# A change to a kernel

A Trainium2 kernel in raw Bass. Each change is traced through the code before it is run; then its result is given, and at the end why.

## The inputs

From the reference program:

~~~python
kernel_name = 'mk_adj_ffn_d1_adj_r2_f8a32e'
_drawn_inputs = setup_inputs
def setup_inputs(seed: int=0):
    np.random.seed(seed)
    _w = jnp.asarray
    def _rec_inputs():
        import jax
        import jax.numpy as jnp
        _gk = jax.random.key(seed)
        x = -0.0005207 + 1.001 * jax.random.normal(jax.random.fold_in(_gk, 1), (2048, 128), jnp.float32)
        _a = jax.random.bernoulli(jax.random.fold_in(_gk, 2), 0.00390625, (2048, 2048))
        _a = jnp.logical_or(_a, jnp.swapaxes(_a, -1, -2))
        _a = jnp.logical_or(_a, jnp.eye(2048, dtype=bool))
        _af = _a.astype(jnp.float32)
        _af = _af * jax.random.uniform(jax.random.fold_in(_gk, 3), (2048, 2048), jnp.float32, 0.05, 1)
        adj = _af
        return (x, adj)
    x, adj = _rec_inputs()
    def _L0_gnn_setup():
        import jax, jax.numpy as jnp
        import numpy as np
        key = jax.random.key(seed)
        k1, k2, k3, k4 = jax.random.split(key, 4)
        N, F_in, F_out = (4096, 128, 128)
        x = jax.random.normal(k1, (N, F_in), dtype=jnp.float32)
        adj = jax.random.uniform(k2, (N, N), dtype=jnp.float32)
        lim = 1.0 / np.sqrt(F_in)
        W = jax.random.uniform(k3, (F_out, F_in), dtype=jnp.float32, minval=-lim, maxval=lim)
        b = jax.random.uniform(k4, (F_out,), dtype=jnp.float32, minval=-lim, maxval=lim)
        return {'x': x, 'adj': adj, 'W': W, 'b': b}
    _L0_gnn_all = _L0_gnn_setup()
    _L0_gnn_in = {k: v for k, v in _L0_gnn_all.items() if k in ('W', 'b')}
    del _L0_gnn_all
    def _L0_ffn_setup():
        import jax, jax.numpy as jnp
        import numpy as np
        D_MODEL = 128
        N_EXPERTS = 16
        HIDDEN = 256
        SCALE = 0.02
        key = jax.random.key(seed)
        ks = jax.random.split(key, 5)
        x = jax.random.normal(ks[0], (4, 4096, D_MODEL), dtype=jnp.float32)
        gate_w = jax.random.normal(ks[1], (D_MODEL, N_EXPERTS), dtype=jnp.float32) * SCALE
        gate_b = jnp.zeros((N_EXPERTS,), dtype=jnp.float32)
        w1 = jax.random.normal(ks[2], (N_EXPERTS, D_MODEL, HIDDEN), dtype=jnp.float32) * SCALE
        w2 = jax.random.normal(ks[3], (N_EXPERTS, D_MODEL, HIDDEN), dtype=jnp.float32) * SCALE
        w3 = jax.random.normal(ks[4], (N_EXPERTS, HIDDEN, D_MODEL), dtype=jnp.float32) * SCALE
        return {'x': x, 'gate_w': gate_w, 'gate_b': gate_b, 'w1': w1, 'w2': w2, 'w3': w3}
    _L0_ffn_all = _L0_ffn_setup()
    _L0_ffn_in = {k: v for k, v in _L0_ffn_all.items() if k in ('gate_w', 'gate_b', 'w1', 'w2', 'w3')}
    del _L0_ffn_all
    return {'x': x, 'adj': adj, 'L0_gnn_W': _L0_gnn_in['W'], 'L0_gnn_b': _L0_gnn_in['b'], 'L0_ffn_gate_w': _L0_ffn_in['gate_w'], 'L0_ffn_gate_b': _L0_ffn_in['gate_b'], 'L0_ffn_w1': _L0_ffn_in['w1'], 'L0_ffn_w2': _L0_ffn_in['w2'], 'L0_ffn_w3': _L0_ffn_in['w3']}
def setup_inputs(seed=0):
    import zlib
    import numpy as np
    out = dict(_drawn_inputs(seed))
    spreads = {'L0_ffn_gate_b': (0.0, 0.8)}
    factors = {'L0_ffn_gate_w': 8.0, 'L0_ffn_w1': 8.0, 'L0_ffn_w2': 8.0, 'L0_ffn_w3': 8.0}
    for name, (base, spread) in spreads.items():
        noise = np.random.default_rng([zlib.crc32(name.encode()), seed]).standard_normal(out[name].shape)
        drawn = base * np.exp(spread * noise) if base else spread * noise
        out[name] = jnp.asarray(drawn.astype(out[name].dtype))
    for name, factor in factors.items():
        out[name] = (out[name] * factor).astype(out[name].dtype)
    return out
~~~

## The kernel

This version passes the check below. Parts that the changes do not touch are left out, as marked.

~~~python
from contextlib import ExitStack
from itertools import count
import numpy as np
import concourse.bass as bass
from concourse import mybir
F32 = mybir.dt.float32
BF16 = mybir.dt.bfloat16
I32 = mybir.dt.int32
U32 = mybir.dt.uint32
ALU = mybir.AluOpType
ACT = mybir.ActivationFunctionType
AX_X = mybir.AxisListType.X
P = 128
BANK = 512
EPS = 1e-5
def graph_moe(nc, x, adj, w_gnn, b_gnn, gate_w, gate_b, w1, w2, w3, out):
    N, D = x.shape
    E, _, HID = w1.shape
    NT = N // P
    TOPK = 2
    RING = 4
    EAGER = BANK // P
    NPAIR = NT // 2
    XG = BANK // D
    NXG = NT // XG
    BLOCKS = BANK // P
    GROUPS = NT // BLOCKS
    HALF = N // 2
    HC = HID // P
    REGION = P + N
    NULL_ROW = E * REGION
    SLOTS = TOPK * N
    NTILE = SLOTS // P + E - 1
    ROW = D + 2
    NTP = NTILE + 1
    assert D == P and HC == 2 and 2 * HID == BANK and NT % RING == 0 and EAGER == RING
    with ExitStack() as ctx:
        def sb(name, shape, dtype=F32):
            return ctx.enter_context(nc.sbuf_tensor(name, shape, dtype))
        def sem(name):
            return ctx.enter_context(nc.semaphore(name))
        x_sorted = nc.dram_tensor("x_sorted", [NULL_ROW + P, ROW], F32, kind="Internal").ap()
        y_tokens = nc.dram_tensor("y_tokens", [SLOTS, D], F32, kind="Internal").ap()
        adjT = sb("adjT", [P, NT * N])
        a_rows = sb("a_rows", [P, RING, N])
        folded = sb("folded", [P, 2, HALF])
# ... lines 47 to 57 left out
        before = sb("before", [P, P], BF16)
# ... lines 59 to 73 left out
        row_sum = sb("row_sum", [P, NT])
# ... lines 75 to 110 left out
        WROW = BANK + HID
# ... lines 112 to 116 left out
        def over(shape, pattern=None, **sizes):
            nonlocal used
            n = int(np.prod(shape))
            part = late[:, used:used + n]
            used += n
            return part.rearrange(pattern, **sizes) if pattern else part
        acc_sb = over([2, 2, P], "p (c t n) -> p c t n", c=2, t=2)
        rows = over([2, 2, TOPK, ROW], "p (c t k n) -> p c t k n", c=2, t=2, k=TOPK)
# ... lines 125 to 132 left out
        bank = [ctx.enter_context(nc.psum_tensor(f"bank{i}", [P, BANK], F32)) for i in range(8)]
# ... lines 134 to 136 left out
        par_loaded = sem("par_loaded")
        a_loaded = [sem(f"a_loaded{i}") for i in range(RING)]
        x_stat = sem("x_stat")
        x_var_ready = sem("x_var_ready")
# ... lines 141 to 148 left out
        transposed = sem("transposed")
        copied = sem("copied")
        fold_done = sem("fold_done")
        row_step = sem("row_step")
        root_ready = sem("root_ready")
        scale_step = sem("scale_step")
        eager_done = sem("eager_done")
        acc_done = sem("acc_done")
        acc_copied = sem("acc_copied")
        back_psum = sem("back_psum")
        mix_step = sem("mix_step")
        var_ready = sem("var_ready")
        rstd_ready = sem("rstd_ready")
        rows_ready = sem("rows_ready")
        dest_ready = sem("dest_ready")
        rowsT_psum = sem("rowsT_psum")
        rowsT_ready = sem("rowsT_ready")
        logits_psum = sem("logits_psum")
        gap_ready = sem("gap_ready")
        e_ready = sem("e_ready")
        pick_step = sem("pick_step")
        member_ready = sem("member_ready")
        members_ready = sem("members_ready")
        rank_psum = sem("rank_psum")
        gate_step = sem("gate_step")
        slot_ready = sem("slot_ready")
        rows_sent = [sem(f"rows_sent{i}") for i in range(2)]
# ... lines 176 to 197 left out
        NCONST = 14
        serial = count()
        LAG = 3
        FULL = NTILE - LAG
        assert FULL % RING == 0
        def load_values(eng, first, n, most):
            regs = [eng.alloc_register(f"{eng.engine}_entry{i}_{next(serial)}") for i in range(n)]
            eng.load(regs, table[0:1, bass.ds(first, n)])
            return [eng.snap(reg, min_val=0, max_val=most) for reg in regs]
        def steps(eng, step, load_weight_columns=None):
            load = load_weight_columns or (lambda first, n: None)
            head = LAG + RING
            v = load(0, head - 1)
# ... lines 211 to 217 left out
            v = load(NTILE - LAG, LAG)
            for i in range(LAG):
                s = NTILE + i
                step(s, s % RING, s // RING, range(i + 1, LAG + 1), lambda n: v[i + LAG - n])
        block = ctx.enter_context(nc.Block())
        @block.sync
        def _(sp):
            x_v = x.rearrange("(i p) d -> p i d", p=P)
            for g in range(NXG):
                part = slice(g * XG, (g + 1) * XG)
                sp.dma_start(x_mid[:, part], x_v[:, part]).then_inc(x_loaded[g], 16)
            def load_rows(k, u):
                sp.dma_start(a_rows[:, u, :], adj[bass.ds(k * P, P), :]).then_inc(a_loaded[u], 16)
            for u in range(RING):
                load_rows(u, u)
            with sp.Fori(0, NT // RING - 1) as r:
                for u in range(RING):
                    sp.wait_ge(transposed, (RING * r + u + 1) * GROUPS)
                    sp.wait_ge(fold_done, RING * r + u + 1)
                    load_rows(RING * r + u + RING, u)
            sp.wait_ge(consts, NCONST)
            for e in range(E + 1):
                sp.dma_start(x_sorted[e * REGION:e * REGION + P, :], pad[:]).then_inc(pads_sent, 16)
            sp.wait_ge(eager_done, 1)
            sp.wait_ge(acc_done, 1)
            w_v = w_all.rearrange("p (e n) -> p e n", e=E)
            sp.dma_start(w_v[:, :, 0:HID], w1.rearrange("e d h -> d e h")).then_inc(w_loaded, 16)
            sp.dma_start(w_v[:, :, HID:BANK], w2.rearrange("e d h -> d e h")).then_inc(w_loaded, 16)
            for c in range(HC):
                sp.dma_start(w_v[:, :, BANK + c * D:BANK + (c + 1) * D],
                             w3[:, c * P:(c + 1) * P, :].rearrange("e h d -> h e d")).then_inc(w_loaded, 16)
            for i in range(2):
                sp.wait_ge(rows_sent[i], 16 * 2 * TOPK * NPAIR // 2)
            sp.wait_ge(pads_sent, 16 * (E + 1))
            sp.wait_ge(table_ready, 1)
            def load_tile(first, u):
                sp.dma_start(xg[:, u, :], x_sorted[bass.ds(first, P), :]).then_inc(xg_loaded[u], 16)
            first = load_values(sp, 0, RING, NULL_ROW)
            for t in range(RING):
                load_tile(first[t], t)
            rounds = NTILE // RING
            with sp.Fori(0, rounds - 1) as r:
                first = load_values(sp, RING * r + RING, RING, NULL_ROW)
                for u in range(RING):
                    sp.wait_ge(meta_ready, RING * r + u + 1)
                    load_tile(first[u], u)
            first = load_values(sp, RING * rounds, NTILE - RING * rounds, NULL_ROW)
            for t in range(RING * rounds, NTILE):
                sp.wait_ge(meta_ready, t - RING + 1)
                load_tile(first[t % RING], t % RING)
            for u in range(RING):
                sp.wait_ge(y_sent[u], 16 * len(range(u, NTILE, RING)))
            z_dram = y_tokens.rearrange("(i p k) d -> p i (k d)", p=P, k=TOPK)
            for q in range(RING):
                part = slice(q * NT // RING, (q + 1) * NT // RING)
                sp.dma_start(z_buf[:, part].rearrange("p i k d -> p i (k d)"), z_dram[:, part]).then_inc(z_loaded[q], 16)
            out_v = out.rearrange("(i p) d -> p i d", p=P)
            for q in range(RING):
                part = slice(q * NT // RING, (q + 1) * NT // RING)
                sp.wait_ge(out_ready, q + 1)
                sp.dma_start(out_v[:, part], x_mid[:, part]).then_inc(out_sent, 16)
            sp.wait_ge(out_sent, 16 * RING)
        @block.gpsimd
        def _(pool):
# ... lines 282 to 293 left out
            nc.gpsimd.memset(zeros_e[:], 0.0).then_inc(consts, 1)
            exact = dict(allow_small_or_imprecise_dtypes=True)
            nc.gpsimd.iota(iota_e[:], pattern=[[1, E]], base=0, channel_multiplier=0, **exact).then_inc(consts, 1)
            nc.gpsimd.iota(region_row[:], pattern=[[REGION, E]], base=P, channel_multiplier=0, **exact).then_inc(consts, 1)
# ... lines 298 to 301 left out
            nc.gpsimd.iota(pad[:, D + 1:ROW].bitcast(I32), pattern=[[0, 1]], base=SLOTS, channel_multiplier=0).then_inc(consts, 1)
            def x_root(g):
                pool.wait_ge(x_var_ready, g + 1)
                part = slice(g * XG, (g + 1) * XG)
                nc.gpsimd.tensor_tensor(x_rstd[:, part], x_var[:, part], minus_half[:, part],
                                        ALU.pow).then_inc(x_rstd_ready, 1)
            def fold(k, u, q, first=False):
                pool.wait_ge(a_loaded[u], 16 * (q + 1))
                if not first:
                    pool.wait_ge(row_step, 3 * (k - 1) - 2)
                nc.gpsimd.tensor_tensor(folded[:, u % 2, :], a_rows[:, u, 0:HALF], a_rows[:, u, HALF:N],
                                        ALU.add).then_inc(fold_done, 1)
            def take_root(k):
                pool.wait_ge(row_step, 3 * k + 3)
                nc.gpsimd.tensor_tensor(root[:, bass.ds(k, 1)], degree[:, bass.ds(k, 1)],
                                        minus_half[:, 0:1], ALU.pow).then_inc(root_ready, 1)
            pool.wait_ge(consts, 2)
            x_root(0)
            x_root(1)
            for k in range(RING):
                fold(k, k, 0, first=k < 2)
                if k == 0:
                    x_root(2)
                    x_root(3)
                else:
                    take_root(k - 1)
            with pool.Fori(0, NT // RING - 1) as r:
                for u in range(RING):
                    fold(RING * r + (RING + u), u, r + 1)
                    take_root(RING * r + (RING + u - 1))
            take_root(NT - 1)
            def pair_root(c):
                pool.wait_ge(var_ready, c + 1)
                nc.gpsimd.tensor_tensor(rstd[:], var[:], minus_half[:, 0:2], ALU.pow).then_inc(rstd_ready, 1)
            def send_rows(c, u):
                pool.wait_ge(slot_ready, c + 1)
                pool.wait_ge(dest_ready, c + 1)
                for t in range(2):
                    for k in range(TOPK):
                        nc.gpsimd.indirect_dma_start(
                            x_sorted, bass.IndirectOffsetOnAxis(ap=slot[:, u, k, t:t + 1], axis=0),
                            rows[:, u, t, k, :], None).then_inc(rows_sent[u], 16)
            pair_root(0)
            for c in range(NPAIR):
                if c + 1 < NPAIR:
                    pair_root(c + 1)
                send_rows(c, c % 2)
# ... lines 349 to 355 left out
        def _(pe):
            pe.wait_ge(consts, 3)
            pe.wait_ge(par_loaded, 16 * 4)
            nc.tensor.transpose(bank[4][:, 0:P], w_nat[:], ident[:])
            nc.tensor.matmul(bank[4][:, P:P + D], ones_row[:], b_row[:], start=True, stop=True).then_inc(wb_psum, 1)
            def support_transpose(g):
                pe.wait_ge(xn_ready, (g + 1) * XG)
                if g >= 2:
                    pe.wait_ge(xnt_ready, g - 1)
                for i in range(XG):
                    mm = nc.tensor.transpose(bank[5 + g % 2][:, i * P:(i + 1) * P], support[:, g * XG + i, :], ident[:])
                mm.then_inc(xnt_psum, 1)
            def support_product(g):
                pe.wait_ge(xnt_ready, g + 1)
                if g == 0:
                    pe.wait_ge(wb_ready, 2)
                else:
                    pe.wait_ge(sup_ready, g)
                for i in range(XG):
                    mm = nc.tensor.matmul(bank[7][:, i * D:(i + 1) * D], xn_t[:, g % 2, i * P:(i + 1) * P], w_t[:],
                                          start=True, stop=True)
                mm.then_inc(sup_psum, 1)
            blocks = adjT[:].rearrange("p (i j n) -> p i j n", i=NT, j=NT)
            def transpose_rows(k, u, q, first=False):
                pe.wait_ge(a_loaded[u], 16 * (q + 1))
                for g in range(GROUPS):
                    if not first:
                        pe.wait_ge(copied, (k - 1) * GROUPS + g + 1)
                    for j in range(BLOCKS):
                        at = (g * BLOCKS + j) * P
                        mm = nc.tensor.transpose(bank[g][:, j * P:(j + 1) * P], a_rows[:, u, at:at + P], ident[:])
                    mm.then_inc(transposed, 1)
            def eager(j, u, start=False, stop=False):
                pe.wait_ge(scale_step, 3 * j + 2)
                mm = nc.tensor.matmul(bank[4][:], scaled_now[:, u, :], blocks[:, 0:EAGER, j, :],
                                      start=start, stop=stop)
                if stop:
                    mm.then_inc(eager_done, 1)
            def eager_at(j, u):
                pe.wait_ge(scale_step, 3 * j + 2)
                v = adjT[:, 0:EAGER * N].rearrange("p (i m) -> p i m", i=EAGER)
                nc.tensor.matmul(bank[4][:], scaled_now[:, u, :], v[:, :, bass.ds(j * P, P)],
                                 start=False, stop=False)
            support_transpose(0)
            for k in range(RING):
                transpose_rows(k, k, 0, first=k == 0)
                if k + 1 < NXG:
                    support_transpose(k + 1)
                support_product(k)
            pe.wait_ge(copied, RING * GROUPS)
            for j in range(RING - 1):
                eager(j, j, start=j == 0)
            with pe.Fori(0, NT // RING - 1) as r:
                for u in range(RING):
                    transpose_rows(RING * r + (RING + u), u, r + 1)
                    eager_at(RING * r + (RING + u - 1), (u - 1) % RING)
            eager(NT - 1, RING - 1, stop=True)
            def gather(c, lo, hi):
                acc = bank[c % 2]
                if lo == 0 and c >= 4:
                    pe.wait_ge(acc_copied, c - 1)
                for j in range(lo, hi):
                    mm = nc.tensor.matmul(acc[:, 0:2 * P], scaled[:, j, :], blocks[:, 2 * c:2 * c + 2, j, :],
                                          start=j == 0, stop=j == NT - 1)
                if hi == NT:
                    mm.then_inc(acc_done, 1)
            def back(c):
                pe.wait_ge(acc_copied, c + 1)
                for t in range(2):
                    mm = nc.tensor.transpose(bank[2][:, t * P:(t + 1) * P], acc_sb[:, c % 2, t, :], ident[:])
                mm.then_inc(back_psum, 1)
            def turn_rows(c):
                pe.wait_ge(rows_ready, c + 1)
                for t in range(2):
                    mm = nc.tensor.transpose(bank[3][:, t * P:(t + 1) * P], rows[:, c % 2, t, 0, 0:D], ident[:])
                mm.then_inc(rowsT_psum, 1)
            def logits(c):
                pe.wait_ge(rowsT_ready, c + 1)
                for t in range(2):
                    o = bank[5][:, t * E:(t + 1) * E]
                    nc.tensor.matmul(o, xT2[:, c % 2, t, :], gate_sb[:], start=True, stop=False)
                    mm = nc.tensor.matmul(o, ones_row[:], gate_b_row[:], start=False, stop=True)
                mm.then_inc(logits_psum, 1)
            def ranks(c):
                pe.wait_ge(member_ready, c + 1)
                if c:
                    pe.wait_ge(members_ready, 2 * c)
                for t in range(2):
                    o = bank[6][:, t * E:(t + 1) * E]
                    nc.tensor.matmul(o, ones_row[:], region_row[:], start=True, stop=False)
                    nc.tensor.matmul(o, ones[:], members[:, c % 2, :], start=False, stop=False)
                    if t:
                        nc.tensor.matmul(o, ones[:], member[:, c % 2, 0, :], start=False, stop=False)
                    mm = nc.tensor.matmul(o, before[:], member[:, c % 2, t, :], start=False, stop=True)
                mm.then_inc(rank_psum, 1)
            pe.wait_ge(scale_step, 3 * NT)
            pe.wait_ge(consts, NCONST)
            back(0)
            gather(2, 0, 4)
            turn_rows(0)
            gather(2, 4, 6)
            logits(0)
            gather(2, 6, 8)
            back(1)
            ranks(0)
            gather(2, 8, 12)
            turn_rows(1)
            gather(2, 12, 14)
            logits(1)
            gather(2, 14, 16)
            for c in range(2, NPAIR - 1):
                back(c)
                ranks(c - 1)
                gather(c + 1, 0, 7)
                turn_rows(c)
                gather(c + 1, 7, 11)
                logits(c)
                gather(c + 1, 11, NT)
            back(NPAIR - 1)
            ranks(NPAIR - 2)
            turn_rows(NPAIR - 1)
            logits(NPAIR - 1)
            ranks(NPAIR - 1)
            pe.wait_ge(members_ready, 2 * NPAIR)
            nc.tensor.matmul(bank[4][0:NTP, 0:E], ones[:, 0:NTP], members[:, NPAIR % 2, :],
                             start=True, stop=True).then_inc(count_psum, 1)
            pe.wait_ge(tab_step, 14)
            for n in range(2):
                mm = nc.tensor.matmul(bank[7][0:1, n * NTP:(n + 1) * NTP], table_col[:, n:n + 1],
                                      ident[0:NTP, 0:NTP], start=True, stop=True)
            mm.then_inc(tab_psum, 1)
            pe.wait_ge(table_ready, 1)
            pe.wait_ge(w_loaded, 16 * 4)
            def step(s, u, q, stages, at):
                if 0 in stages:
                    pe.wait_ge(xg_loaded[u], 16 * (q + 1))
                    nc.tensor.transpose(bank[u % 2][:, 0:P], xg[:, u, 0:D], ident[:]).then_inc(xgT_psum, 1)
                if 1 in stages:
                    v = (u - 1) % 2
                    pe.wait_ge(xgT_ready, s)
                    nc.tensor.matmul(bank[2 + v][:], xgT[:, v, :], w_all[:, bass.ds(at(1), BANK)],
                                     start=True, stop=True).then_inc(h_psum, 1)
                if 2 in stages:
                    v = u % 2
                    pe.wait_ge(hid_ready, s - 1)
                    for c in range(HC):
                        mm = nc.tensor.transpose(bank[4 + v][:, c * P:(c + 1) * P], hid[:, v, c * P:(c + 1) * P],
                                                 ident[:])
                    mm.then_inc(hidT_psum, 1)
                if 3 in stages:
                    v = (u - 3) % 2
                    pe.wait_ge(hidT_ready, s - 2)
                    if 2 not in stages:
                        pe.wait_ge(y_ready, s - 4)
                    for c in range(HC):
                        mm = nc.tensor.matmul(bank[6 + v][:, 0:D], hidT[:, v, c * P:(c + 1) * P],
                                              w_all[:, bass.ds(at(3) + (BANK + c * D), D)], start=c == 0, stop=c == HC - 1)
                    mm.then_inc(y_psum, 1)
            steps(pe, step, lambda first, n: load_values(pe, first + NTP, n, (E - 1) * WROW))
        @block.scalar
        def _(act):
# ... lines 517 to 523 left out
            def copy_xn(g):
                act.wait_ge(xnt_psum, g + 1)
                if g >= 2:
                    act.wait_ge(sup_psum, g - 1)
                nc.scalar.copy(xn_t[:, g % 2, :], bank[5 + g % 2][:]).then_inc(xnt_ready, 1)
            def copy_rows(k):
                for g in range(GROUPS):
                    act.wait_ge(transposed, k * GROUPS + g + 1)
                    nc.scalar.copy(adjT[:, bass.ds(k * N + g * BANK, BANK)], bank[g][:]).then_inc(copied, 1)
            copy_xn(0)
            for k in range(RING):
# ... lines 535 to 537 left out
            with act.Fori(0, NT - RING) as k:
                copy_rows(RING + k)
            def copy_acc(c):
                if c >= 2:
                    act.wait_ge(back_psum, c - 1)
                if c < 2:
                    act.wait_ge(eager_done, 1)
                    src = bank[4][:, c * 2 * P:(c + 1) * 2 * P]
                else:
                    act.wait_ge(acc_done, c - 1)
                    src = bank[c % 2][:, 0:2 * P]
                nc.scalar.copy(acc_sb[:, c % 2].rearrange("p t n -> p (t n)"), src).then_inc(acc_copied, 1)
            def route(c):
                if c >= 2:
                    act.wait_ge(rows_sent[c % 2], 16 * 2 * TOPK * (c // 2))
                nc.scalar.copy(rows[:, c % 2, :, :, D + 1].bitcast(I32), dest[:, 2 * c:2 * c + 2, :]).then_inc(dest_ready, 1)
                act.wait_ge(rowsT_psum, c + 1)
                nc.scalar.copy(xT2[:, c % 2].rearrange("p t n -> p (t n)"), bank[3][:, 0:2 * P]).then_inc(rowsT_ready, 1)
                act.wait_ge(gap_ready, c + 1)
                nc.scalar.activation(e_gap[:], gap[:], ACT.Exp).then_inc(e_ready, 1)
            act.wait_ge(consts, NCONST)
            copy_acc(0)
            copy_acc(1)
            for c in range(NPAIR):
                route(c)
                if c >= 1 and c + 1 < NPAIR:
                    copy_acc(c + 1)
            def step(s, u, q, stages, at):
                if 1 in stages:
                    v = (u - 1) % 2
                    act.wait_ge(h_psum, s)
                    nc.scalar.activation(sil[:, v, :], bank[2 + v][:, 0:HID], ACT.Silu).then_inc(sil_ready, 1)
                if 2 in stages:
                    v = u % 2
                    act.wait_ge(hidT_psum, s - 1)
                    nc.scalar.copy(hidT[:, v, :], bank[4 + v][:, 0:HID]).then_inc(hidT_ready, 1)
            steps(act, step)
        @block.vector
        def _(dve):
            def x_moments(g):
                at = 2 * XG * g
                dve.wait_ge(x_loaded[g], 16)
                for n in range(XG):
                    nc.vector.bn_stats(x_stats[:, g * XG + n, :], x_mid[:, g * XG + n, :]).then_inc(x_stat, 1)
                for n in range(XG):
                    dve.wait_ge(x_stat, at + n + 1)
                    nc.vector.bn_aggr(x_mv[:, g * XG + n, :], x_stats[:, g * XG + n, :]).then_inc(x_stat, 1)
                dve.wait_ge(x_stat, at + 2 * XG)
                part = slice(g * XG, (g + 1) * XG)
                nc.vector.tensor_scalar(x_var[:, part], x_mv[:, part, 1], EPS, None, ALU.add).then_inc(x_var_ready, 1)
            def normalise_x(g):
                dve.wait_ge(x_rstd_ready, g + 1)
                for i in range(g * XG, (g + 1) * XG):
                    nc.vector.tensor_scalar(support[:, i, :], x_mid[:, i, :], x_mv[:, i, 0:1], x_rstd[:, i:i + 1],
                                            ALU.subtract, ALU.mult).then_inc(xn_ready, 1)
            def add_b(g):
                dve.wait_ge(sup_psum, g + 1)
                dve.wait_ge(wb_ready, 2)
                nc.vector.tensor_tensor(support[:, g * XG:(g + 1) * XG, :],
                                        bank[7][:].rearrange("p (i d) -> p i d", d=D),
                                        b_all[:].unsqueeze(1).to_broadcast([P, XG, D]), ALU.add).then_inc(sup_ready, 1)
            def sum_rows(k, u):
                dve.wait_ge(fold_done, k + 1)
                col = bass.ds(k, 1)
                nc.vector.tensor_reduce(row_sum[:, col], folded[:, u % 2, :], AX_X, ALU.add).then_inc(row_step, 1)
                dve.wait_ge(row_step, 3 * k + 1)
                nc.vector.tensor_scalar(no_degree[:, col], row_sum[:, col], -1.0, None, ALU.is_equal).then_inc(row_step, 1)
                dve.wait_ge(row_step, 3 * k + 2)
                nc.vector.scalar_tensor_tensor(out=degree[:, col], in0=row_sum[:, col], scalar=1.0,
                                               in1=no_degree[:, col], op0=ALU.add, op1=ALU.add).then_inc(row_step, 1)
            def scale_rows(k, u, first=False):
                col = bass.ds(k, 1)
                dve.wait_ge(root_ready, k + 1)
                if isinstance(k, int) and k < NXG:
                    dve.wait_ge(sup_ready, k + 1)
                nc.vector.tensor_tensor(dinv[:, col], root[:, col], no_degree[:, col], ALU.subtract).then_inc(scale_step, 1)
                dve.wait_ge(scale_step, 3 * k + 1)
                if not first:
                    dve.wait_ge(transposed, k * GROUPS + 1)
                nc.vector.tensor_scalar(scaled_now[:, u, :], support[:, bass.ds(k, 1), :].rearrange("p a d -> p (a d)"),
                                        dinv[:, col], None, ALU.mult).then_inc(scale_step, 1)
                dve.wait_ge(scale_step, 3 * k + 2)
                nc.vector.tensor_copy(scaled[:, bass.ds(k, 1), :].rearrange("p a d -> p (a d)"),
                                      scaled_now[:, u, :])
                nc.vector.scalar_tensor_tensor(
                    out=x_mid[:, bass.ds(k, 1), :].rearrange("p a d -> p (a d)"), in0=scaled_now[:, u, :],
                    scalar=dinv[:, col], in1=x_mid[:, bass.ds(k, 1), :].rearrange("p a d -> p (a d)"),
                    op0=ALU.mult, op1=ALU.add).then_inc(scale_step, 1)
            x_moments(0)
            x_moments(1)
            normalise_x(0)
            x_moments(2)
            normalise_x(1)
            x_moments(3)
            for k in range(RING):
                sum_rows(k, k)
                if k < 2:
                    normalise_x(k + 2)
                add_b(k)
                if k:
                    scale_rows(k - 1, k - 1, first=True)
            with dve.Fori(0, NT // RING - 1) as r:
                for u in range(RING):
                    sum_rows(RING * r + (RING + u), u)
                    k = RING * r + (RING + u - 1)
                    scale_rows(k, (u - 1) % RING)
            scale_rows(NT - 1, RING - 1)
            def mix(c):
                dve.wait_ge(back_psum, c + 1)
                for t in range(2):
                    i = 2 * c + t
                    nc.vector.scalar_tensor_tensor(out=x_mid[:, i, :], in0=bank[2][:, t * P:(t + 1) * P],
                                                   scalar=dinv[:, i:i + 1], in1=x_mid[:, i, :],
                                                   op0=ALU.mult, op1=ALU.add).then_inc(mix_step, 1)
                for t in range(2):
                    dve.wait_ge(mix_step, 6 * c + 1 + t)
                    nc.vector.bn_stats(stats[:, t, :], x_mid[:, 2 * c + t, :]).then_inc(mix_step, 1)
                for t in range(2):
                    dve.wait_ge(mix_step, 6 * c + 3 + t)
                    nc.vector.bn_aggr(mv[:, t, :], stats[:, t, :]).then_inc(mix_step, 1)
                dve.wait_ge(mix_step, 6 * c + 6)
                nc.vector.tensor_scalar(var[:], mv[:, :, 1], EPS, None, ALU.add).then_inc(var_ready, 1)
            def fill_rows(c):
                dve.wait_ge(rstd_ready, c + 1)
                if c >= 2:
                    dve.wait_ge(rows_sent[c % 2], 16 * 2 * TOPK * (c // 2))
                for k in range(TOPK):
                    for t in range(2):
                        v = nc.vector.tensor_scalar(rows[:, c % 2, t, k, 0:D], x_mid[:, 2 * c + t, :], mv[:, t, 0:1],
                                                    rstd[:, t:t + 1], ALU.subtract, ALU.mult)
                    if k == 0:
                        v.then_inc(rows_ready, 1)
            def choose(c):
                at = 6 * c
                dve.wait_ge(logits_psum, c + 1)
                for t in range(2):
                    nc.vector.max(best[:, t, :], bank[5][:, t * E:(t + 1) * E]).then_inc(pick_step, 1)
                dve.wait_ge(pick_step, at + 2)
                nc.vector.tensor_tensor(gap[:], best[:, :, 1], best[:, :, 0], ALU.subtract).then_inc(gap_ready, 1)
                for t in range(2):
                    v = nc.vector.max_index(best_at[:, t, :], best[:, t, :], bank[5][:, t * E:(t + 1) * E])
                v.then_inc(pick_step, 1)
                dve.wait_ge(pick_step, at + 3)
                for k in range(TOPK):
                    v = nc.vector.tensor_tensor(chosen[:, k], iota_e[:].unsqueeze(1).to_broadcast([P, 2, E]),
                                                best_at[:, :, k:k + 1].to_broadcast([P, 2, E]), ALU.is_equal)
                v.then_inc(pick_step, 1)
                dve.wait_ge(pick_step, at + 4)
                nc.vector.tensor_tensor(member[:, c % 2], chosen[:, 0], chosen[:, 1], ALU.add).then_inc(member_ready, 1)
                dve.wait_ge(member_ready, c + 1)
                nc.vector.tensor_tensor(members[:, 2, :], members[:, c % 2, :], member[:, c % 2, 0, :],
                                        ALU.add).then_inc(members_ready, 1)
                dve.wait_ge(members_ready, 2 * c + 1)
                nc.vector.tensor_tensor(members[:, (c + 1) % 2, :], members[:, 2, :], member[:, c % 2, 1, :],
                                        ALU.add).then_inc(members_ready, 1)
                dve.wait_ge(e_ready, c + 1)
                nc.vector.tensor_scalar(e_sum[:], e_gap[:], 1.0, None, ALU.add).then_inc(pick_step, 1)
                dve.wait_ge(pick_step, at + 5)
                nc.vector.reciprocal(rows[:, c % 2, :, 0, D], e_sum[:]).then_inc(pick_step, 1)
            def place(c):
                dve.wait_ge(pick_step, 6 * c + 6)
                nc.vector.tensor_tensor(rows[:, c % 2, :, 1, D], e_gap[:], rows[:, c % 2, :, 0, D], ALU.mult)
                dve.wait_ge(rank_psum, c + 1)
                for k in range(TOPK):
                    v = nc.vector.tensor_tensor(picked[:, k], chosen[:, k],
                                                bank[6][:, 0:2 * E].rearrange("p (t e) -> p t e", t=2), ALU.mult)
                v.then_inc(gate_step, 1)
                dve.wait_ge(gate_step, 2 * c + 1)
                nc.vector.tensor_reduce(slot_f[:], picked[:], AX_X, ALU.add).then_inc(gate_step, 1)
                dve.wait_ge(gate_step, 2 * c + 2)
                nc.vector.tensor_copy(slot[:, c % 2], slot_f[:]).then_inc(slot_ready, 1)
            dve.wait_ge(consts, NCONST)
            dve.wait_ge(scale_step, 3 * NT)
            for c in range(NPAIR):
                mix(c)
                if c:
                    place(c - 1)
                fill_rows(c)
                choose(c)
            place(NPAIR - 1)
            chain = [0]
            def link(v):
                chain[0] += 1
                v.then_inc(tab_step, 1)
                dve.wait_ge(tab_step, chain[0])
            dve.wait_ge(count_psum, 1)
            link(nc.vector.tensor_copy(cnt[:], bank[4][0:NTP, 0:E]))
            link(nc.vector.tensor_scalar(cnt_up[:], cnt[:], float(P - 1), None, ALU.add))
            link(nc.vector.tensor_scalar(tiles_i[:], cnt_up[:], P.bit_length() - 1, None, ALU.arith_shift_right))
            link(nc.vector.tensor_copy(tiles_f[:], tiles_i[:]))
            link(nc.vector.tensor_tensor_scan(upto[:], tiles_f[:], zeros_e[:], 0.0, ALU.add, ALU.add))
            link(nc.vector.tensor_tensor(prior[:], upto[:], tiles_f[:], ALU.subtract))
            link(nc.vector.scalar_tensor_tensor(out=end_row[:], in0=prior[:], scalar=float(P), in1=cnt[:],
                                                op0=ALU.mult, op1=ALU.add))
            link(nc.vector.tensor_tensor(end_row[:], end_row[:], region_col[:], ALU.add))
            link(nc.vector.tensor_scalar(passed[:], upto[:], tile_no[:], 0.0, ALU.is_le, ALU.add, accum_out=n_passed[:]))
            link(nc.vector.scalar_tensor_tensor(out=is_own[:], in0=prior[:], scalar=tile_no[:], in1=passed[:],
                                                op0=ALU.is_le, op1=ALU.subtract))
            link(nc.vector.scalar_tensor_tensor(out=end_row[:], in0=is_own[:], scalar=1.0, in1=end_row[:],
                                                op0=ALU.mult, op1=ALU.mult, accum_out=start_sum[:]))
            link(nc.vector.tensor_scalar(live[:], n_passed[:], float(E), None, ALU.is_lt))
            link(nc.vector.tensor_scalar(start_sum[:], start_sum[:], tile_row[:], float(-NULL_ROW), ALU.subtract, ALU.add))
            nc.vector.tensor_scalar(table_col[:, 0:1], start_sum[:], live[:], float(NULL_ROW), ALU.mult, ALU.add)
            nc.vector.tensor_scalar(table_col[:, 1:2], n_passed[:], float(E - 1), float(WROW), ALU.min,
                                    ALU.mult).then_inc(tab_step, 1)
            dve.wait_ge(tab_psum, 1)
            nc.vector.tensor_copy(table[:], bank[7][0:1, 0:2 * NTP]).then_inc(table_ready, 1)
            def step(s, u, q, stages, at):
                if 0 in stages:
                    dve.wait_ge(xgT_psum, s + 1)
                    nc.vector.tensor_copy(xgT[:, u % 2, :], bank[u % 2][:, 0:P]).then_inc(xgT_ready, 1)
                    if not isinstance(s, int) or s >= RING:
                        dve.wait_ge(y_ready, s - LAG)
                    nc.vector.tensor_copy(meta[:, u, :], xg[:, u, D:ROW]).then_inc(meta_ready, 1)
                if 1 in stages:
                    v = (u - 1) % 2
                    dve.wait_ge(sil_ready, s)
                    nc.vector.tensor_tensor(hid[:, v, :], sil[:, v, :], bank[2 + v][:, HID:BANK],
                                            ALU.mult).then_inc(hid_ready, 1)
                if 3 in stages:
                    v, w = (u - 3) % 2, (u - 3) % RING
                    dve.wait_ge(y_psum, s - 2)
                    if not isinstance(s, int) or s - LAG >= RING:
                        dve.wait_ge(y_sent[w], 16 * (q_of(s, q, u)))
                    dve.wait_ge(meta_ready, s - 2)
                    nc.vector.tensor_copy(y_dest[:, w, :], meta[:, w, 1:2])
                    nc.vector.tensor_scalar(y_out[:, w, :], bank[6 + v][:, 0:D], meta[:, w, 0:1], None,
                                            ALU.mult).then_inc(y_ready, 1)
            def q_of(s, q, u):
                return q - (1 if u < LAG else 0)
            steps(dve, step)
            per = NT // RING
            for q in range(RING):
                part = slice(q * per, (q + 1) * per)
                dve.wait_ge(z_loaded[q], 16)
                nc.vector.tensor_tensor(z_buf[:, part, 0, :], z_buf[:, part, 0, :], z_buf[:, part, 1, :],
                                        ALU.add).then_inc(z_sum, 1)
                dve.wait_ge(z_sum, q + 1)
                nc.vector.tensor_tensor(x_mid[:, part, :], x_mid[:, part, :], z_buf[:, part, 0, :],
                                        ALU.add).then_inc(out_ready, 1)
_INS = ["x", "adj", "L0_gnn_W", "L0_gnn_b", "L0_ffn_gate_w", "L0_ffn_gate_b", "L0_ffn_w1", "L0_ffn_w2", "L0_ffn_w3"]
def kernel(**inputs):
# ... lines 780 to 783 left out
    for name in _INS:
        a = np.ascontiguousarray(inputs[name])
        arrays[f"in_{name}"] = a
        args.append(nc.dram_tensor(f"in_{name}", a.shape, mybir.dt.from_np(a.dtype), kind="ExternalInput").ap())
    out = nc.dram_tensor("out", inputs["x"].shape, F32, kind="ExternalOutput").ap()
# ... lines 789 to 792 left out
~~~

## The check

Each version is built for the chip and then run in the instruction-level simulator with its race detector on. The run must end, and the outputs must be finite and agree with the reference within bounds. A version can fail by a data race, a semaphore race, a deadlock, NaN or inf, wrong values, a read of memory that it has not written, or a refusal by the build. The simulator fills memory that was never written with NaN and refuses most reads of bytes that still belong to an earlier tile.

## Change 1, to the kernel above

~~~diff
--- before.py
+++ after.py
@@ -233,7 +233,10 @@
             with sp.Fori(0, NT // RING - 1) as r:
                 for u in range(RING):
                     sp.wait_ge(transposed, (RING * r + u + 1) * GROUPS)
-                    sp.wait_ge(fold_done, RING * r + u + 1)
+                    if u:
+                        sp.wait_ge(fold_done, RING * r + u)
+                    else:
+                        sp.wait_ge(row_step, 3 * RING * r + 1)
                     load_rows(RING * r + u + RING, u)
             sp.wait_ge(consts, NCONST)
             for e in range(E + 1):
@@ -318,13 +321,11 @@
             pool.wait_ge(consts, 2)
             x_root(0)
             x_root(1)
-            for k in range(RING):
-                fold(k, k, 0, first=k < 2)
-                if k == 0:
-                    x_root(2)
-                    x_root(3)
-                else:
-                    take_root(k - 1)
+            x_root(2)
+            x_root(3)
+            for k in range(1, RING):
+                fold(k, k, 0, first=k < 3)
+                take_root(k - 1)
             with pool.Fori(0, NT // RING - 1) as r:
                 for u in range(RING):
                     fold(RING * r + (RING + u), u, r + 1)
@@ -403,17 +404,18 @@
                     support_transpose(k + 1)
                 support_product(k)
             pe.wait_ge(copied, RING * GROUPS)
-            for j in range(RING - 1):
+            for j in range(RING - 2):
                 eager(j, j, start=j == 0)
             with pe.Fori(0, NT // RING - 1) as r:
                 for u in range(RING):
                     transpose_rows(RING * r + (RING + u), u, r + 1)
-                    eager_at(RING * r + (RING + u - 1), (u - 1) % RING)
-            eager(NT - 1, RING - 1, stop=True)
+                    eager_at(RING * r + (RING + u - 2), (u - 2) % RING)
             def gather(c, lo, hi):
                 acc = bank[c % 2]
                 if lo == 0 and c >= 4:
                     pe.wait_ge(acc_copied, c - 1)
+                if c == 2 and hi == NT:
+                    pe.wait_ge(scale_step, 3 * NT)
                 for j in range(lo, hi):
                     mm = nc.tensor.matmul(acc[:, 0:2 * P], scaled[:, j, :], blocks[:, 2 * c:2 * c + 2, j, :],
                                           start=j == 0, stop=j == NT - 1)
@@ -448,27 +450,48 @@
                         nc.tensor.matmul(o, ones[:], member[:, c % 2, 0, :], start=False, stop=False)
                     mm = nc.tensor.matmul(o, before[:], member[:, c % 2, t, :], start=False, stop=True)
                 mm.then_inc(rank_psum, 1)
-            pe.wait_ge(scale_step, 3 * NT)
+            pe.wait_ge(copied, NT * GROUPS)
             pe.wait_ge(consts, NCONST)
+            gather(2, 0, 10)
+            eager(NT - 2, RING - 2)
+            eager(NT - 1, RING - 1, stop=True)
+            gather(2, 10, 11)
             back(0)
-            gather(2, 0, 4)
+            gather(2, 11, NT)
+            gather(3, 0, 1)
             turn_rows(0)
-            gather(2, 4, 6)
+            gather(3, 1, 2)
+            back(1)
+            gather(3, 2, 3)
             logits(0)
-            gather(2, 6, 8)
-            back(1)
+            gather(3, 3, 7)
+            back(2)
             ranks(0)
-            gather(2, 8, 12)
+            gather(3, 7, 8)
             turn_rows(1)
-            gather(2, 12, 14)
+            gather(3, 8, 10)
             logits(1)
-            gather(2, 14, 16)
-            for c in range(2, NPAIR - 1):
+            gather(3, 10, NT)
+            ranks(1)
+            turn_rows(2)
+            gather(4, 0, 2)
+            logits(2)
+            gather(4, 2, 3)
+            back(3)
+            gather(4, 3, 6)
+            ranks(2)
+            gather(4, 6, 10)
+            turn_rows(3)
+            gather(4, 10, 12)
+            logits(3)
+            gather(4, 12, NT)
+            for c in range(4, NPAIR - 1):
+                gather(c + 1, 0, 1)
                 back(c)
                 ranks(c - 1)
-                gather(c + 1, 0, 7)
+                gather(c + 1, 1, 8)
                 turn_rows(c)
-                gather(c + 1, 7, 11)
+                gather(c + 1, 8, 11)
                 logits(c)
                 gather(c + 1, 11, NT)
             back(NPAIR - 1)
@@ -558,9 +581,12 @@
             act.wait_ge(consts, NCONST)
             copy_acc(0)
             copy_acc(1)
-            for c in range(NPAIR):
+            route(0)
+            copy_acc(2)
+            route(1)
+            for c in range(2, NPAIR):
                 route(c)
-                if c >= 1 and c + 1 < NPAIR:
+                if c + 1 < NPAIR:
                     copy_acc(c + 1)
             def step(s, u, q, stages, at):
                 if 1 in stages:
@@ -597,9 +623,13 @@
                                         bank[7][:].rearrange("p (i d) -> p i d", d=D),
                                         b_all[:].unsqueeze(1).to_broadcast([P, XG, D]), ALU.add).then_inc(sup_ready, 1)
             def sum_rows(k, u):
-                dve.wait_ge(fold_done, k + 1)
                 col = bass.ds(k, 1)
-                nc.vector.tensor_reduce(row_sum[:, col], folded[:, u % 2, :], AX_X, ALU.add).then_inc(row_step, 1)
+                if isinstance(k, int) and k == 0:
+                    dve.wait_ge(a_loaded[0], 16)
+                    nc.vector.tensor_reduce(row_sum[:, col], a_rows[:, 0, :], AX_X, ALU.add).then_inc(row_step, 1)
+                else:
+                    dve.wait_ge(fold_done, k)
+                    nc.vector.tensor_reduce(row_sum[:, col], folded[:, u % 2, :], AX_X, ALU.add).then_inc(row_step, 1)
                 dve.wait_ge(row_step, 3 * k + 1)
                 nc.vector.tensor_scalar(no_degree[:, col], row_sum[:, col], -1.0, None, ALU.is_equal).then_inc(row_step, 1)
                 dve.wait_ge(row_step, 3 * k + 2)
@@ -634,13 +664,14 @@
                 if k < 2:
                     normalise_x(k + 2)
                 add_b(k)
-                if k:
-                    scale_rows(k - 1, k - 1, first=True)
+                if k >= 2:
+                    scale_rows(k - 2, k - 2, first=True)
             with dve.Fori(0, NT // RING - 1) as r:
                 for u in range(RING):
                     sum_rows(RING * r + (RING + u), u)
-                    k = RING * r + (RING + u - 1)
-                    scale_rows(k, (u - 1) % RING)
+                    k = RING * r + (RING + u - 2)
+                    scale_rows(k, (u - 2) % RING)
+            scale_rows(NT - 2, RING - 2)
             scale_rows(NT - 1, RING - 1)
             def mix(c):
                 dve.wait_ge(back_psum, c + 1)
~~~

### Trace

1. Hunks in diff order (NT=16, RING=4, GROUPS=4, NPAIR=8).
- sp: reload of `a_rows[u]` waits `fold_done` one lower, or `row_step` at u=0.
- pool: fold of row 0 removed, `x_root(2)` and `x_root(3)` moved earlier, `first=k < 3`.
- pe eager: lag one becomes lag two; the last two eager calls leave this place.
- gather: a `scale_step` wait moves inside.
- pe schedule: a new interleave of gather, back, ranks, turn_rows and logits; banks 0 to 6.
- act: `copy_acc(2)` moves between `route(0)` and `route(1)`.
- dve: `sum_rows(0)` reads `a_rows[:, 0, :]` directly; scale lag becomes two.

2. Row reload. The fold of row k now makes `fold_done` equal k. For u=1, r=0, row 5 overwrites slot 1 after `fold_done` ≥ 1, the fold of row 1. For u=3, r=2, the wait is 11, the fold of row 11. For u=0, r=0, `row_step` ≥ 1 is the direct reduce of row 0; r=1 gives 13, the reduce of row 4, which itself waited `fold_done` ≥ 4. PE's reads are covered by `transposed`. The count agrees everywhere.

3. Does the folded ring still hold? fold(1) writes half 1 and fold(2) half 0, neither used before. fold(3) waits `row_step` ≥ 3*2-2 = 4, the reduce of row 1. fold(4) waits 7, the reduce of row 2. fold(15) waits 40, the reduce of row 13. Each reduce waits `fold_done` ≥ k. This is closed by `pool.wait_ge(row_step, 3 * (k - 1) - 2)`.

4. Startup deadlock? Pool needs `x_var_ready` 4 before fold(1). DVE issues x_moments(2) and x_moments(3) before `sum_rows(0)`, needing only x_rstd from roots 0 and 1, which pool has issued first. `sum_rows(0)` needs only `a_loaded[0]`. Then take_root(0) waits `row_step` 3, which it gives. No cycle. The new reduce is a VectorE read of SBUF along the free axis, legal, of bytes loaded by sp.

5. Lag of two. DVE prologue scales rows 0 and 1; the loop scales 2..13 with slots (u-2)%4 = 2,3,0,1; the tail scales 14 in slot 2 and 15 in slot 3. PE mirrors this: eager 0 and 1, then 2..13, then 14 and 15. Slot reuse: scaling row k waits `transposed` ≥ 4k+1, so transpose_rows(k) has begun finishing; PE issued eager(k-3) before it, hence eager(k-4) too. The Trainium skill's TensorE page states that matmuls start and complete in program order, so the old reader is finished. For k=14 the wait is 57 and eager(10) precedes it. Support rows 0..7 need add_b(0) and add_b(1): scale_rows(1) waits `sup_ready` 2. Rows 8 onward come after many waits on later DVE completions. This part holds.

6. Early gather. `gather(2, 0, 10)` writes bank 0 after `pe.wait_ge(copied, NT * GROUPS)`, so ACT's last reads of the bank are over and rows 4 and 5 of adjT are present. It reads scaled rows 0..9; row 9 needs `scale_step` 30, and eager_at(13) waited 41. Row 10 follows too. Rows up to 15 need 48, and `if c == 2 and hi == NT` waits it before rows 11..15. Bank 4's eager group stays open meanwhile, in another bank, so its written-bits are untouched. The first `acc_done` is still gather(2), so sp's weight load keeps its meaning.

7. Now the new schedule, bank 2. `back(c)` writes `bank[2][:, t * P:(t + 1) * P]` for both t, with no double buffering; `mix(c)` on DVE reads the same columns. So back(c) must follow mix(c-1). back's own wait is only `acc_copied` ≥ c+1. The protection must come from earlier PE waits, or from what ACT had waited for before the copy that this wait counts.
- back(1): PE has passed turn_rows(0), `rows_ready` ≥ 1, which DVE raises in fill_rows(0), after mix(0). Ordered.
- back(3): PE has passed turn_rows(2), `rows_ready` ≥ 3, after mix(2). Ordered.
- back(4) and later: logits(c-1) precedes. Ordered.
- back(2): the PE order is back(1), gather(3,2,3), logits(0), gather(3,3,7), back(2), ranks(0), gather(3,7,8), turn_rows(1). The wait `rows_ready` ≥ 2 comes after back(2), not before.

8. Could another path carry mix(1) to PE before back(2)? logits(0) needs `rowsT_ready` 1, from `rowsT_psum` 1, from turn_rows(0): only mix(0). back(2) needs `acc_copied` 3, from copy_acc(2), which waits `back_psum` ≥ 1 and `acc_done` ≥ 1 and follows route(0) on ACT. route(0) waits `gap_ready` ≥ 1, raised midway in choose(0). DVE's order is mix(0), fill_rows(0), choose(0), mix(1): the gap comes before mix(1). DVE even waits `e_ready` 1 near the end of choose(0), the same Exp after which ACT goes straight to copy_acc(2). From there DVE runs two small ops then mix(1), while ACT copies and PE transposes. Nothing orders the two sides.

9. Consequence: mix(1)'s two reads of bank 2 and back(2)'s two writes to bank 2, same quadrants, are unordered. The Trainium skill's PSUM page says TensorE writing and VectorE reading one bank and quadrant together is a collision; if the write lands first, mix(1) would take pair 2's data. Before the change, back(2) stood after logits(1), whose `rowsT_ready` 2 implied mix(1).

10. Remaining places, briefly. turn_rows(1) on bank 3 follows logits(0), so ACT's copy is done. logits(1) on bank 5 follows ranks(0), `member_ready` 1, after max_index. ranks(1) on bank 6 follows logits(1), after place(0). gather(4) on bank 0 waits `acc_copied` 3. copy_acc(2) reuses `acc_sb[:, 0]` after `back_psum` 1. No circular wait shows: ACT reaches copy_acc(2) once route(0) ends. The overlay lines (112-116) are left out; the printed waits around acc_sb are unchanged.

11. Weighing: deadlock, stale counts and operand legality all close. One fault stands, the missing order between mix(1) and back(2) on bank 2; a detector that compares orderings should report it whatever the timing. The forecast is a data race.

Verdict before the run: it fails with a data race (chance of passing: 5 in 100).

### Result

The version failed with a data race.

~~~text
PsumBankConflict: PSUM bank conflict (core 0): DVE READ(bank2) and the earlier PE WRITE(bank2) both use PSUM bank 2, partitions 0-31, and nothing orders them: the earlier instruction is PE instruction #341 and engine DVE is only synchronized with PE instructions through #335.
Prior Instruction I-1113 :  PE Matmult out=[dt.float32@bank2_set+128:[[512, 128], [1, 128]]] in=[dt.float32@ident_set:[[128, 128], [1, 128]], dt.float32@a_rows_set+128:[[8192, 128], [1, 128]]] start_tensor_calc=True stop_tensor_calc=True is_transpose=True tile_size=(128, 128) tile_position=(0, 0)  update:S[back_psum]++1
Current Instruction I-2337 : DVE TensorScalarPtr wait:S[back_psum]>=2 out=[dt.float32@x_mid_set+256:[[2048, 128], [1, 128]]] in=[dt.float32@bank2_set:[[512, 128], [1, 128]], dt.float32@dinv_set+2:[[16, 128], [1, 1]], dt.float32@x_mid_set+256:[[2048, 128], [1, 128]]] op0=AluOpType.mult reverse0=False op1=AluOpType.add reverse1=False apply_transpose=False is_tensor_scalar_addr=False is_scalar_tensor_tensor=True is_tensor_tensor_scan=False negate_second_output=False  update:S[mix_step]++1
~~~

## Trying a fix

Step 7 found it. The read waiting `back_psum`>=2 at `x_mid_set+256` is `mix(1)`, t=0; PE #341, writing `bank2_set+128`, is `back(2)`, t=1; DVE is synchronized only through #335. A `var_ready` wait in `back` supplies the missing order and keeps the new schedule.

~~~diff
--- before.py
+++ after.py
@@ -423,4 +423,6 @@
                     mm.then_inc(acc_done, 1)
             def back(c):
+                if c:
+                    pe.wait_ge(var_ready, c)
                 pe.wait_ge(acc_copied, c + 1)
                 for t in range(2):
~~~

DVE raises `var_ready` to c at the end of `mix(c - 1)`, behind its wait for all six `mix_step` increments, so both bank 2 reads precede `back(c)`. The risk is a circular wait: `mix(1)` needs `back(1)` and, through `choose(0)`, `logits(0)` and the Exp of `route(0)`, all issued before `back(2)`. Later pairs already have this order. The other banks and the member buffers recount cleanly; an overlay in left-out lines is the remaining doubt. Chance of passing: 89 in 100.

The patched version passed the check.

The run confirms that `pe.wait_ge(var_ready, c)` restores the order and closes no cycle; the patched version was not run on a chip. This is a real cure. It orders slightly more than needed: besides the two bank reads it waits for the statistics and the variance of `mix(c - 1)`, so `back(2)` gives up its overlap with those. Moving `back(2)` behind `turn_rows(1)` would be another place (not run), but gives up part of the new schedule.

## Why change 1 failed

The deciding rule is per bank and quadrant, so the different columns of the reported pair do not matter; the message and the Trainium skill's PSUM page both give it. In the passing kernel `turn_rows(1)` stood before `back(2)` as well, and its `rows_ready` 2 proved `mix(1)` done. A chip is exposed too: the page gives `PSUM_COLLISION` and wrong reads on overlap (not run).

The trace in hindsight. The forecast of the trace was right. Steps 7 and 8 decided it: `back(2)` is the only `back` that no earlier wait orders behind the previous `mix`, and `gap_ready` 1 precedes `mix(1)`. Step 9 had the bank and quadrant rule. Step 5 holds for support rows 8 onward, though it names no wait: one is `row_step` 13 in `sum_rows(4)`, on a reduce that DVE issues after `add_b(3)`. Step 10 left the overlay lines open; the message shows the source of `back(2)` inside `a_rows`, so `acc_sb` overlays that buffer. The patched version passed with the rest of the new order in place.

To carry over. When a PE schedule is reordered around a PSUM bank, check for each write which earlier wait proves that the previous readers of that bank in the same quadrants finished, since the protection may have come only from a neighbouring call's semaphore.
